# A change to a kernel

A Trainium2 kernel in raw Bass. Each change is traced through the code before it is run; then its result is given, and at the end why.

## The inputs

The reference program's inputs, by name, type and shape:

~~~text
x: float32 [8, 512, 256]
ctx_1024: float32 [8, 512, 256]
mask_BxSxS2_if1: int32 [8, 512, 512]
L0_ffn_gate_w: float32 [8, 256]
L0_ffn_gate_up_proj: float32 [8, 2048, 256]
L0_ffn_down_proj: float32 [8, 256, 1024]
L1_xattn_Wq: float32 [256, 256]
L1_xattn_bq: float32 [256]
L1_xattn_Wk: float32 [256, 256]
L1_xattn_bk: float32 [256]
L1_xattn_Wv: float32 [256, 256]
L1_xattn_bv: float32 [256]
L1_xattn_Wo: float32 [256, 256]
L1_xattn_bo: float32 [256]
L1_ffn_Wq: float32 [256, 512]
L1_ffn_Wkv: float32 [256, 1024]
L1_ffn_Ws: float32 [256, 8]
L1_ffn_Wo: float32 [8, 64, 256]
L1_ffn_bo: float32 [8, 256]
~~~

## The kernel

This version passes the check below. Parts that the changes do not touch are left out, as marked.

~~~python
from contextlib import ExitStack
import concourse.bass as bass
from concourse import mybir
ALU = mybir.AluOpType
ACT = mybir.ActivationFunctionType
AX = mybir.AxisListType
F32 = mybir.dt.float32
BF16 = mybir.dt.bfloat16
F32R = mybir.dt.float32r
I32 = mybir.dt.int32
U32 = mybir.dt.uint32
P = 128
B, S, D = 8, 512, 256
KC = D // P
TB = S // P
NT = B * TB
E, F = 8, 1024
FC = F // P
TOPK = 2
XT = 2 * P
MAXT = NT * TOPK * P // XT + E - 1
EPS = 1e-5
HEADS, DK = 16, 16
G, HG = 4, 4
SH, SDK, STOP = 8, 64, 3
# ... lines 26 to 29 left out
    def sb(self, name, shape, dt=F32):
        return self.ctx.enter_context(self.nc.sbuf_tensor(f"{self.tag}_{name}", shape, dt))
    def ps(self, name, shape, dt=F32):
        return self.ctx.enter_context(self.nc.psum_tensor(f"{self.tag}_{name}", shape, dt))
    def sem(self, name):
        self.sems.append(self.ctx.enter_context(self.nc.semaphore(f"{self.tag}_{name}")))
        return self.sems[-1]
# ... lines 37 to 66 left out
        mv = m.sb("mv", [P, NT, 2])
        std = m.sb("std", [P, NT])
        rstd = m.sb("rstd", [P, NT])
# ... lines 70 to 76 left out
        qk = m.sb("qk", [P, KC, 1])
        ex = m.sb("ex", [P, KC, S])
        at = m.sb("at", [P, 2, KC, S])
        negmax = m.sb("negmax", [P, KC * B])
# ... lines 81 to 84 left out
        wk, wv, bk = m.sb("wk", [P, KC, D]), m.sb("wv", [P, KC, D]), m.sb("bk", [P, KC])
# ... lines 86 to 134 left out
            def rest(b, c):
                pe.wait_ge(kh_ready, b * KC + c + 1)
                pe.matmul(kv[c][:, :], minus[:, :], kp[:, b % 2, 0, c, :], start=False, stop=True, skip_group_check=True).then_inc(kl_full, 1)
# ... lines 138 to 265 left out
            def add(b, par):
                dve.wait_ge(att_ready, b + 1)
                dve.tensor_tensor(x[:, bass.ds(b * TB, TB), :], att[par][:, :, :], x[:, bass.ds(b * TB, TB), :], ALU.add).then_inc(x_added, 1)
                dve.wait_ge(x_added, b + 3)
                for i in range(TB):
                    dve.bn_stats(stats[:, bass.ds(b * TB + i, 1), :], x[:, bass.ds(b * TB + i, 1), :]).then_inc(st2_done, 1)
# ... lines 272 to 290 left out
    for w, part in blocks:
        last = pool.tensor_tensor(part[:, 0, :].rearrange("p (t n) -> p t n", n=P), w.rearrange("p (t n) -> p t n", n=P),
                                  ones[:, :].rearrange("p (a n) -> p a n", a=1).to_broadcast([P, 4, P]), ALU.mult)
    last.then_inc(heads_done, 1)
    pool.wait_ge(heads_done, e + 1)
    for w, part in blocks:
        last = pool.tensor_tensor(part[:, 1, :], w, part[:, 0, :].bitcast(F32), ALU.subtract)
# ... lines 298 to 301 left out
        mv = m.sb("mv", [P, NT, 2])
        std, rstd, eps = m.sb("std", [P, NT]), m.sb("rstd", [P, NT]), m.sb("eps", [P, 1])
        zeros = m.sb("zeros", [P, 4 * D])
        gateT = m.sb("gateT", [P, KC, E])
        xt = m.sb("xt", [P, 2, KC, P])
# ... lines 307 to 328 left out
        xn_ready, xtp_ready, xt_ready, lg_ready, lg_out = (m.sem("xn_ready"), m.sem("xtp_ready"), m.sem("xt_ready"),
                                                           m.sem("lg_ready"), m.sem("lg_out"))
# ... lines 331 to 455 left out
def experts(nc, io, rows, outs, ident, ones, tile_at, bias, flag, raw, parts, w_in, heads_done, w_ready, done_sems):
    with ExitStack() as ctx:
        m = Names(nc, ctx, "ex")
        gu_p, dn_p = parts
        H = XT // P
        xin = m.sb("xin", [P, H, D])
        xp = m.sb("xp", [P, 2, KC, XT], F32R)
# ... lines 463 to 477 left out
        x_in, xtp_ready, xh_ready, xl_ready, g_ready, s_ready, u_ready, h_ready, hh_ready, hl_ready, yp_ready, y_ready, stored = (
            m.sem(n) for n in ("x_in", "xtp_ready", "xh_ready", "xl_ready", "g_ready", "s_ready", "u_ready", "h_ready",
                               "hh_ready", "hl_ready", "yp_ready", "y_ready", "stored"))
        block = ctx.enter_context(nc.Block())
        Q = FC // 2
        PIECES = B * S // P
# ... lines 484 to 545 left out
            def head():
                act.copy(xp[:, 0, :, :], xtp[:, :, :]).then_inc(xh_ready, 1)
# ... lines 548 to 584 left out
            def low(n, q):
                dve.wait_ge(hh_ready, n)
                dve.tensor_tensor(hp[:, 1, 2 * q:2 * q + 2, :], h[:, 2 * q:2 * q + 2, :], hp[:, 0, 2 * q:2 * q + 2, :].bitcast(F32),
                                  ALU.subtract).then_inc(hl_ready, 1)
# ... lines 589 to 611 left out
def cross_attention(nc, io, outs, x, weight, place, ident, ones, bias, flag, q_d, k_d, v_d, weights, w_in):
    with ExitStack() as ctx:
        m = Names(nc, ctx, "ca")
        HALF, RM = P // 2, 3 * DK
        wq, wo, bq, bv, bo = (weights[n] for n in ("wq", "wo", "bq", "bv", "bo"))
# ... lines 617 to 622 left out
        st6, mv, rstd, wk1 = m.sb("st6", [P, TB, 6]), m.sb("mv", [P, TB, 2]), m.sb("rstd", [P, TB]), m.sb("wk1", [P, 5, TB])
        xn, xT = m.sb("xn", [P, TB, D]), m.sb("xT", [P, KC, S])
# ... lines 625 to 631 left out
        negmax = m.sb("negmax", [P, 2, 2, 2, TB])
        zrow = m.sb("zrow", [2, S])
        mfull, mrow = m.sb("mfull", [HG * TB, P]), m.sb("mrow", [HG * TB, 2, P], F32R)
        pr = m.sb("pr", [P, 2, HG, S])
        vw = m.sb("vw", [P, G, TB, HG, 32])
# ... lines 637 to 640 left out
        st = [m.ps(f"st{i}", [P, S]) for i in range(2)]
        av, misc = m.ps("av", [P, S]), m.ps("misc", [P, S])
        set_up, set_late, bvb_ready = m.sem("set_up"), m.sem("set_late"), m.sem("bvb_ready")
# ... lines 644 to 651 left out
        stack_in = [m.sem(f"stack_in{g}") for g in range(G)]
        na_full, max_done, st_full, exp_done = m.sem("na_full"), m.sem("max_done"), m.sem("st_full"), m.sem("exp_done")
        mh_ready, ml_ready, m_in = m.sem("mh_ready"), m.sem("ml_ready"), m.sem("m_in")
        av_done, av_free = m.sem("av_done"), m.sem("av_free")
        rec_ready, bo_added = m.sem("rec_ready"), m.sem("bo_added")
        misc_full, misc_free = m.sem("misc_full"), m.sem("misc_free")
        block = ctx.enter_context(nc.Block())
        SETUP = 3 + 2 * G
        LOAD = 16 * 14
        SLOTS, RUNS = TB * HG, TB * HG // 2
        JOBS = [("m", 0, 0), ("n0", 0, 3), ("t0", 0, 5), ("xT0", 0, 6), ("t1", 0, 7),
                ("m", 1, 0), ("xT1", 1, 1), ("n1", 1, 3), ("o0", 1, 5), ("rv", 1, 7),
                ("m", 2, 0), ("o1", 2, 1), ("n2", 2, 3), ("q0", 2, 5),
                ("m", 3, 0), ("n3", 3, 3), ("q1", 3, 5)]
        LAST = ["n0", "t0", "t1", "o0", "o1"]
        FIRST = [("bo", 0, None), ("rv", 0, None), ("xT0", 0, None), ("xT1", 0, None), ("q0", 0, None), ("q1", 0, None), ("xT0", 1, 2), ("xT1", 1, 3),
                 ("rv", 1, 5), ("m", 0, 7), ("q0", 1, 11), ("q1", 1, 13)]
        AHEAD = 3
        nj, nf = len(JOBS), len(FIRST)
        def jobs_at(g, r):
            return [(n, j[0]) for n, j in enumerate(JOBS) if j[1:] == (g, r)]
# ... lines 673 to 677 left out
        def _(sp):
# ... lines 679 to 696 left out
            def load_q(g, b):
                for j in range(2):
                    for r in range(3):
                        lo = j * HALF + r * DK
# ... lines 701 to 746 left out
        def _(pe):
            def bank_free(n):
                if not (isinstance(n, int) and n == 0):
                    pe.wait_ge(misc_free, n)
            def max_rows(n, a, par):
                bank_free(n)
                pe.wait_ge(max_done, a * RUNS + RUNS + 2)
                pe.transpose(misc[0:HG * TB, 0:P], negmax[:, par, :, :, :].rearrange("p j i t -> p (j i t)"), ident[:, :]).then_inc(misc_full, 1)
            def output(n, c):
                bank_free(n)
                for t in range(2):
                    tok = (2 * c + t) * P
                    for i in range(KC):
                        last = pe.matmul(misc[:, t * D:(t + 1) * D], outT[:, i, tok:tok + P], wo[:, i, :], start=(i == 0), stop=(i == KC - 1))
                last.then_inc(misc_full, 1)
# ... lines 762 to 791 left out
            def score_a(g, b, s, a, masked):
# ... lines 793 to 806 left out
            def score_b(g, b, s, u, masked):
                t, i, j = s // HG, s % 2, s // 2 % 2
                rows = slice(j * HALF, (j + 1) * HALF)
                if s == 0:
                    pe.wait_ge(m_in, u * 64 + 64)
                pe.wait_ge(exp_done, u * SLOTS + s + 1)
                if masked:
                    pe.matmul(st[i][:, :], ident16[:, :], nbT[:, b % 3, t, :], start=True, stop=False)
                pe.matmul(st[i][:, :], k_stack[g][rows, i, t * P:(t + 1) * P], q_stack[g][rows, i, :],
                          start=not masked, stop=True).then_inc(st_full, 1)
# ... lines 817 to 821 left out
            def all_units(masked):
# ... lines 823 to 832 left out
                with pe.Fori(0, B) as b:
                    for g in range(G):
                        u = b * G + g
                        for r in range(RUNS):
# ... lines 837 to 849 left out
                            for n, name in jobs_at(g, r):
                                job = b * nj + (nf + n)
# ... lines 852 to 998 left out
        def _(dve):
# ... lines 1000 to 1037 left out
            def maximum(g, r, a):
                dve.wait_ge(na_full, a * RUNS + r + 1)
                dve.tensor_reduce(negmax[:, g % 2, 1 - r % 2, :, r // 2], na[r % 2][:, :, :], AX.X, ALU.max, negate=True).then_inc(max_done, 1)
# ... lines 1041 to 1128 left out
            with dve.Fori(B - AHEAD, B) as b:
                units(b, False)
            for n, name in enumerate(LAST, B * nj + nf):
# ... lines 1132 to 1138 stand in the diff
        xt = m.sb("xt", [P, KC, B * S])
        ws = m.sb("ws", [P, KC, SH])
        sig, top, topf = m.sb("sig", [P, NT, SH]), m.sb("top", [P, NT, 8]), m.sb("topf", [P, NT, 8])
        topi = m.sb("topi", [P, NT, 8], U32)
        hot = m.sb("hot", [P, STOP, NT, SH])
        kept = m.sb("kept", [P, 2, NT, SH])
# ... lines 1145 to 1150 stand in the diff
        ws_in_s, xn_ready, xtp_ready, xt_ready, lg_ready, sig_ready, step = (
            m.sem(n) for n in ("ws_in", "xn_ready", "xtp_ready", "xt_ready", "lg_ready", "sig_ready", "step"))
        gate_ready, gtp_ready, gT_ready, stored = (m.sem(n) for n in ("gate_ready", "gtp_ready", "gT_ready", "stored"))
        st6, std, eps = m.sb("st6", [P, NT, 6]), m.sb("std", [P, NT]), m.sb("eps", [P, 1])
# ... lines 1155 to 1179 stand in the diff
                pe.wait_ge(xt_ready, t + 1)
                for c in range(KC):
                    last = pe.matmul(lg[:, t, :], xt[:, c, t * P:(t + 1) * P], ws[:, c, :], start=(c == 0), stop=(c == KC - 1))
# ... lines 1183 to 1195 left out
            for b in range(B):
                if b >= 2:
                    pe.wait_ge(gT_ready, b - 1)
                for t in range(TB):
                    last = pe.transpose(gtp[b % 2][:, t * P:(t + 1) * P], gate[:, b * TB + t, :], ident[:, :])
                last.then_inc(gtp_ready, 1)
        @block.scalar
        def _(act):
# ... lines 1204 to 1209 stand in the diff
                    b = t // TB
                    act.wait_ge(stats_ready, b + 1)
                    act.activation(std[:, b * TB:(b + 1) * TB], mv[:, b * TB:(b + 1) * TB, 1], ACT.Sqrt, bias=eps[:, 0:1]).then_inc(std_ready, 1)
# ... lines 1213 to 1222 left out
        def _(dve):
# ... lines 1224 to 1263 left out
            dve.tensor_tensor(gate[:, :, :], sig[:, :, :], kept[:, 1, :, :], ALU.mult).then_inc(gate_ready, 1)
            for b in range(B):
                n_b = slice(b * S, (b + 1) * S)
                dve.wait_ge(gT_ready, b + 1)
# ... lines 1268 to 1288 stand in the diff
        rec, factor = m.sb("rec", [P, S]), m.sb("factor", [P, S])
        outT = m.sb("outT", [P, C, S])
        tick, tock = m.sb("tick", [P, 1]), m.sb("tock", [P, 1])
        na = [m.ps(f"na{i}", [P, S]) for i in range(2)]
        st = [m.ps(f"st{i}", [P, 2, S]) for i in range(2)]
        av, misc = m.ps("av", [P, S]), m.ps("misc", [P, S])
        set_up, sel_set, sel_in = m.sem("set_up"), m.sem("sel_set"), m.sem("sel_in")
        xT_in, gT_in = m.sem("xT_in"), m.sem("gT_in")
        head_ready = m.sem("head_ready")
        stack_in = [m.sem(f"stack_in{c}") for c in range(C)]
        na_full, max_done, st_full, exp_done = m.sem("na_full"), m.sem("max_done"), m.sem("st_full"), m.sem("exp_done")
        mh_ready, ml_ready = m.sem("mh_ready"), m.sem("ml_ready")
        av_done, av_free, acc_done, outT_ready = m.sem("av_done"), m.sem("av_free"), m.sem("acc_done"), m.sem("outT_ready")
        rec_ready, factor_ready = m.sem("rec_ready"), m.sem("factor_ready")
# ... lines 1303 to 1334 stand in the diff
                        sp.dma_start(dst[c][lo:lo + H, h, :].bitcast(F32), part[name][h * H:(h + 1) * H, :].bitcast(F32)).then_inc(stack_in[c], 16)
            def load_stacks(c, nq):
                sp.wait_ge(misc_free, nq + 1)
                stack(c, ((q1, 0, "qh"), (q1, H, "ql"), (q2, 0, "qh")))
                sp.dma_start(q2[c][H:H + 2, :, :].bitcast(F32), zrow[:, :].rearrange("p (a n) -> p a n", a=1).to_broadcast([2, 2, S])).then_inc(stack_in[c], 16)
                sp.wait_ge(misc_free, nq + 2)
# ... lines 1341 to 1365 stand in the diff
            sp.wait_ge(out_done, 16 * (B + 1))
            for c in range(C):
                sp.wait_ge(stack_in[c], LOAD * (B + 1 if c < 3 else B))
            sp.wait_ge(xT_in, 16 * (B + 1))
            sp.wait_ge(gT_in, 32 * B)
        @block.tensor
        def _(pe):
            def bank_free(n):
                if not (isinstance(n, int) and n == 0):
                    pe.wait_ge(misc_free, n)
            def max_rows(n, a, par, h):
# ... lines 1377 to 1400 stand in the diff
                for h in range(2):
                    last = pe.matmul(misc[h * H:(h + 1) * H, :], ones[:, 0:H], acc[:, h, :], start=True, stop=True, skip_group_check=True)
                last.then_inc(misc_full, 1)
# ... lines 1404 to 1421 stand in the diff
                    pe.wait_ge(stack_in[c], b * LOAD + LOAD)
                pe.wait_ge(max_done, a * SLOTS + (s + 1))
                pe.matmul(na[s % 2][:, :], q1[c][:, h, t * P:(t + 1) * P], k1[c][:, h, :], start=True, stop=False)
                pe.matmul(na[s % 2][:, :], q2[c][:, h, t * P:(t + 1) * P], k2[c][:, h, :], start=False, stop=True).then_inc(na_full, 1)
            def score_b(c, s, u):
                t, h = s // 2, s % 2
                if h == 0:
                    pe.wait_ge(exp_done, u * TB + (t + 1))
                out = st[t % 2][:, h, :]
                pe.matmul(out, k1[c][:, h, t * P:(t + 1) * P], q1[c][:, h, :], start=True, stop=False)
                last = pe.matmul(out, k2[c][:, h, t * P:(t + 1) * P], q2[c][:, h, :], start=False, stop=True)
                if h:
                    last.then_inc(st_full, 1)
            def values(c, t):
                for h in range(2):
                    last = pe.matmul(av[h * H:(h + 1) * H, :], vw[:, c, t, h * H:(h + 1) * H], pr[:, t, h, :],
                                     start=(t == 0), stop=(t == TB - 1), skip_group_check=True)
                last.then_inc(av_done, 1)
# ... lines 1440 to 1446 stand in the diff
                for s in range(SLOTS):
                    score_a(a, 0, s, a)
# ... lines 1449 to 1491 stand in the diff
                act.wait_ge(misc_full, n + 1)
# ... lines 1493 to 1501 stand in the diff
                act.copy(sumS[:, :], misc[:, :]).then_inc(misc_free, 1)
            def take(u):
                act.wait_ge(av_done, u * TB + 4)
                act.wait_ge(outT_ready, u + 1)
                act.copy(avs[:, :], av[:, :]).then_inc(av_free, 1)
            def m_out(n, c, h):
                act.wait_ge(misc_full, n + 1)
# ... lines 1509 to 1544 stand in the diff
        def _(pool):
# ... lines 1546 to 1552 stand in the diff
            pool.wait_ge(sel_set, 1)
            pool.affine_select(out=sel[:, :], in_=sel[:, :], compare_op=ALU.is_ge, fill=0.0,
                               base=0, pattern=[[1, SH * H]], channel_multiplier=-H).then_inc(sel_set, 1)
            pool.wait_ge(sel_set, 2)
            pool.affine_select(out=sel[:, :], in_=sel[:, :], compare_op=ALU.is_ge, fill=0.0,
                               base=H - 1, pattern=[[-1, SH * H]], channel_multiplier=H).then_inc(sel_set, 1)
            def gated(c, u):
# ... lines 1560 to 1568 stand in the diff
                    for t in (2, 3):
                        pool.wait_ge(exp_done, u * TB + (t + 3))
                        pool.wait_ge(acc_done, u * 3 + (t + 2))
                        pool.tensor_tensor(acc[:, :, :], acc[:, :, :], pr[:, t, :, :], ALU.add).then_inc(acc_done, 1)
                        if t == 2:
                            gated((g - 1) % C, u)
            gated(C - 1, B * C)
        @block.vector
        def _(dve):
# ... lines 1578 to 1589 stand in the diff
            def reciprocal(n, u, i):
                dve.wait_ge(misc_free, n + 1)
                half = slice(i * S // 2, (i + 1) * S // 2)
                dve.reciprocal(rec[:, half], sumS[:, half]).then_inc(rec_ready, 1)
            def gate(n, u):
                dve.wait_ge(misc_full, n + 1)
                dve.wait_ge(rec_ready, u * 2 + 4)
                dve.wait_ge(outT_ready, u + 1)
                dve.tensor_tensor(factor[:, :], misc[:, :], rec[:, :], ALU.mult).then_inc(factor_ready, 1)
                dve.wait_ge(factor_ready, u + 1)
                dve.memset(tick[:, :], 0.0).then_inc(misc_free, 1)
            def add(n, i, b):
                dve.wait_ge(misc_full, n + 1)
                t = b * TB + 2 * i
                tiles = x[:, t:t + 2, :] if isinstance(b, int) else x[:, bass.ds(t, 2), :]
                dve.tensor_tensor(tiles, misc[:, :].rearrange("p (t n) -> p t n", t=2), tiles, ALU.add).then_inc(misc_free, 1)
            for c in range(C):
                dve.memset(k2[c][H:P, :, :].bitcast(F32), 1.0).then_inc(set_up, 1)
                dve.memset(q2[c][H:P, :, :].bitcast(F32), 0.0).then_inc(set_up, 1)
# ... lines 1609 to 1614 stand in the diff
                dve.memset(rec[:, i:i + 1], 0.0).then_inc(rec_ready, 1)
            dve.wait_ge(max_done, 2)
            dve.wait_ge(exp_done, 2)
# ... lines 1618 to 1644 stand in the diff
            for i in range(2):
                add(last_job(f"o{i}"), i, B - 1)
            dve.wait_ge(misc_free, last_job("o1") + 1)
def build(nc, io):
    with ExitStack() as ctx:
        m = Names(nc, ctx, "all")
        ident, before, ones = m.sb("ident", [P, P]), m.sb("before", [P, P]), m.sb("ones", [P, P])
        iota8 = m.sb("iota8", [P, E])
        x = m.sb("x", [P, NT, D])
        stats = m.sb("stats", [P, NT, 6])
        mv, rstd = m.sb("mv", [P, NT, 2]), m.sb("rstd", [P, NT])
# ... lines 1656 to 1659 left out
        rows = nc.dram_tensor("expert_rows", ((MAXT + 1) * XT, D), F32).ap()
        outs = nc.dram_tensor("expert_outs", (MAXT * XT, D), F32).ap()
        bias = nc.dram_tensor("mask_bias", (2 * B * S, S), BF16).ap()
# ... lines 1663 to 1670 stand in the diff
            w = Names(nc, c2, "moe")
            raw = (w.sb("gu_raw", [P, KC, 2 * F]), w.sb("dn_raw", [P, FC, D]))
            parts = ([w.sb(f"gu_p{i}", [P, 2, KC, 2 * F], F32R) for i in range(2)],
                     [w.sb(f"dn_p{i}", [P, 2, FC, D], F32R) for i in range(2)])
            w_in, heads_done, w_ready = w.sem("w_in"), w.sem("heads_done"), w.sem("w_ready")
# ... lines 1676 to 1678 left out
            experts(nc, io, rows, outs, ident, ones, tile_at, bias, flag, raw, parts, w_in, heads_done, w_ready, done_sems)
        with ExitStack() as c2:
            w = Names(nc, c2, "cross")
            weights = {"wq": w.sb("wq", [P, KC, D]), "wo": w.sb("wo", [P, KC, D]), "bq": w.sb("bq", [P, KC]), "bv": w.sb("bv", [P, KC]), "bo": w.sb("bo", [P, D])}
# ... lines 1683 to 1693 stand in the diff
    return {
        "x": f(np.reshape(a["x"], (B * S, D))),
# ... lines 1696 to 1709 left out
def kernel(**inputs):
# ... lines 1711 to 1715 left out
    io = {name: nc.dram_tensor(name, v.shape, mybir.dt.from_np(v.dtype), kind="ExternalInput").ap() for name, v in arrays.items()}
    io["out"] = nc.dram_tensor("out", (B * S, D), F32, kind="ExternalOutput").ap()
# ... lines 1718 to 1720 left out
~~~

## The check

Each version is built for the chip and then run in the instruction-level simulator with its race detector on. The run must end, and the outputs must be finite and agree with the reference within bounds. A version can fail by a data race, a semaphore race, a deadlock, NaN or inf, wrong values, a read of memory that it has not written, or a refusal by the build. The simulator fills memory that was never written with NaN and refuses most reads of bytes that still belong to an earlier tile.

## Change 1, to the kernel above

~~~diff
--- before.py
+++ after.py
@@ -1132,7 +1132,7 @@
                 if name[0] != "t":
                     evacuate(n, name, None, B * G + 1, B - 1, B + 1)
             dve.wait_ge(misc_free, B * nj + nf + len(LAST))
-def self_gates(nc, io, x, mv, rstd, ident, iota8, xT_d, gT_d, weights):
+def self_gates(nc, io, x, mv, rstd, ident, iota8, xT_d, gT_d, weights, wo, bo3):
     with ExitStack() as ctx:
         m = Names(nc, ctx, "sg")
         xn = m.sb("xn", [P, 4, D])
@@ -1145,6 +1145,9 @@
         gate = m.sb("gate", [P, NT, SH])
         gT = m.sb("gT", [SH, B * S])
         gh, gl = m.sb("gh", [SH, B * S], F32R), m.sb("gl", [SH, B * S], F32R)
+        raw = {n: m.sb("raw_" + n, [P, KC, SH * SDK]) for n in weights}
+        bo, boh, bol = m.sb("bo", [SH, D]), m.sb("boh", [SH, D], F32R), m.sb("bol", [SH, D], F32R)
+        xp = m.sb("xp", [P, 2, 2, KC, S], F32R)
         xtp = [m.ps(f"xtp{i}", [P, KC, P]) for i in range(2)]
         lg = m.ps("lg", [P, NT, SH])
         gtp = [m.ps(f"gtp{i}", [SH, S]) for i in range(2)]
@@ -1155,25 +1158,46 @@
         st_ready, stats_ready, std_ready, rstd_ready, eps_set, w_in = (
             m.sem(n) for n in ("st_ready", "stats_ready", "std_ready", "rstd_ready", "eps_set", "w_in"))
         gh_ready, gl_ready = m.sem("gh_ready"), m.sem("gl_ready")
+        xh_ready, xl_ready, wh_ready, wl_ready, bo_put = (m.sem(n) for n in ("xh_ready", "xl_ready", "wh_ready", "wl_ready", "bo_put"))
+        x_put = [m.sem(f"x_put{i}") for i in range(2)]
         block = ctx.enter_context(nc.Block())
         @block.gpsimd
         def _(pool):
-            for w, name in weights[:-1]:
-                pool.dma_start(w[:, :, :], io[name].rearrange("(c p) n -> p c n", p=P)).then_inc(w_in, 16)
-            w, name = weights[-1]
-            pool.dma_start(w[:, :], io[name]).then_inc(w_in, 16)
-            pool.wait_ge(w_in, 16 * len(weights))
+            for n in weights:
+                pool.dma_start(raw[n][:, :, :], io[n].rearrange("(c p) n -> p c n", p=P)).then_inc(w_in, 16)
+            pool.dma_start(bo[:, :], io["sbo"]).then_inc(w_in, 16)
+            pool.dma_start(wo[:, :, :], io["sWo"].rearrange("(c p) n -> p c n", p=P)).then_inc(w_in, 16)
+            pool.memset(bo3[:, :].bitcast(F32), 0.0).then_inc(wl_ready, 1)
+            def low(b):
+                pool.wait_ge(xh_ready, b + 1)
+                pool.tensor_tensor(xp[:, b % 2, 1, :, :], xt[:, :, b * S:(b + 1) * S], xp[:, b % 2, 0, :, :].bitcast(F32), ALU.subtract).then_inc(xl_ready, 1)
+            for b in range(2):
+                low(b)
+            for i, n in enumerate(weights):
+                pool.wait_ge(wh_ready, i + 1)
+                pool.tensor_tensor(weights[n][:, 1, :, :], raw[n][:, :, :], weights[n][:, 0, :, :].bitcast(F32), ALU.subtract).then_inc(wl_ready, 1)
+                low(b + 1 + i)
+            pool.wait_ge(wh_ready, 4)
+            pool.tensor_tensor(bol[:, :], bo[:, :], boh[:, :].bitcast(F32), ALU.subtract).then_inc(wl_ready, 1)
+            for b in range(5, B):
+                low(b)
+            pool.wait_ge(w_in, 16 * 5)
         @block.sync
         def _(sp):
             sp.dma_start(ws[:, :, :], io["sWs"].rearrange("(c p) e -> p c e", p=P)).then_inc(ws_in_s, 16)
             for b in range(B):
-                sp.wait_ge(xt_ready, (b + 1) * TB)
-                sp.dma_start(xT_d.rearrange("(c p) n -> p c n", p=P)[:, :, b * S:(b + 1) * S], xt[:, :, b * S:(b + 1) * S]).then_inc(stored, 16)
+                sp.wait_ge(xl_ready, b + 1)
+                sp.dma_start(xT_d.rearrange("(r c p) n -> p r c n", r=2, p=P)[:, :, :, b * S:(b + 1) * S], xp[:, b % 2, :, :, :].bitcast(F32)).then_inc(x_put[b % 2], 16)
+            sp.wait_ge(wl_ready, 5)
+            for lo, part in ((0, boh), (SH, boh), (2 * SH, bol)):
+                sp.dma_start(bo3[lo:lo + SH, :].bitcast(F32), part[:, :].bitcast(F32)).then_inc(bo_put, 16)
             sp.wait_ge(gl_ready, B)
-            sp.dma_start(gT_d[0:SH, :], gT[:, :]).then_inc(stored, 16)
-            sp.dma_start(gT_d[SH:2 * SH, :], gh[:, :].bitcast(F32)).then_inc(stored, 16)
-            sp.dma_start(gT_d[2 * SH:3 * SH, :], gl[:, :].bitcast(F32)).then_inc(stored, 16)
-            sp.wait_ge(stored, 16 * (B + 3))
+            sp.dma_start(gT_d[0:SH, :], gh[:, :].bitcast(F32)).then_inc(stored, 16)
+            sp.dma_start(gT_d[SH:2 * SH, :], gl[:, :].bitcast(F32)).then_inc(stored, 16)
+            sp.wait_ge(stored, 16 * 2)
+            sp.wait_ge(bo_put, 16 * 3)
+            for i in range(2):
+                sp.wait_ge(x_put[i], 16 * (B // 2))
         @block.tensor
         def _(pe):
             def gate_tile(t):
@@ -1204,6 +1228,17 @@
             def copy_out(t):
                 act.wait_ge(xtp_ready, t + 1)
                 act.copy(xt[:, :, t * P:(t + 1) * P], xtp[t % 2][:, :, :]).then_inc(xt_ready, 1)
+                if t % TB == TB - 1:
+                    b = t // TB
+                    act.wait_ge(xt_ready, t + 1)
+                    if b >= 2:
+                        act.wait_ge(x_put[b % 2], 16 * (b // 2))
+                    act.copy(xp[:, b % 2, 0, :, :], xt[:, :, b * S:(b + 1) * S]).then_inc(xh_ready, 1)
+                    if b == 1:
+                        act.wait_ge(w_in, 16 * 5)
+                        for n in weights:
+                            act.copy(weights[n][:, 0, :, :], raw[n][:, :, :]).then_inc(wh_ready, 1)
+                        act.copy(boh[:, :], bo[:, :]).then_inc(wh_ready, 1)
             act.wait_ge(eps_set, 1)
             for t in range(NT):
                 if t % TB == 0:
@@ -1268,21 +1303,22 @@
                 dve.tensor_copy(gh[:, n_b], gT[:, n_b]).then_inc(gh_ready, 1)
                 dve.wait_ge(gh_ready, b + 1)
                 dve.tensor_tensor(gl[:, n_b], gT[:, n_b], gh[:, n_b].bitcast(F32), ALU.subtract).then_inc(gl_ready, 1)
-def self_attention(nc, io, x, ident, ones, xT_d, gT_d, wq, wk, wv, wo, bo):
+def self_attention(nc, io, x, ident, ones, xT_d, gT_d, weights, wo, bo3):
     with ExitStack() as ctx:
         m = Names(nc, ctx, "sa")
         C = SH // 2
         H = SDK
         sel = m.sb("sel", [SH, SH * H])
-        sel2 = m.sb("sel2", [2 * SH, SH * H], F32R)
-        gparts = m.sb("gparts", [2 * SH, S], F32R)
-        xT, gT = m.sb("xT", [P, KC, S]), m.sb("gT", [SH, S])
+        sel2 = m.sb("sel2", [P, SH * H], F32R)
+        gparts = m.sb("gparts", [P, S], F32R)
+        identr = m.sb("identr", [P, P], F32R)
+        xT = m.sb("xT", [P, 2, KC, S], F32R)
         part = {n: m.sb(n, [P, S], F32R) for n in ("qh", "ql", "kh", "kl")}
         q1, q2, k1, k2 = ([m.sb(f"{n}_{c}", [P, 2, S], F32R) for c in range(C)] for n in ("q1", "q2", "k1", "k2"))
         zrow = m.sb("zrow", [2, S])
         vw = m.sb("vw", [P, C, TB, P])
         negmax = m.sb("negmax", [P, 2, 2, TB])
-        parts = m.sb("parts", [P, 2, 2, TB, 2])
+        parts = m.sb("parts", [P, 2, 2, TB, P], F32R)
         pr = m.sb("pr", [P, TB, 2, S])
         acc = m.sb("acc", [P, 2, S])
         avs, sumS = m.sb("avs", [P, S]), m.sb("sumS", [P, S])
@@ -1303,32 +1339,30 @@
         misc_full, misc_free = m.sem("misc_full"), m.sem("misc_free")
         out_done = m.sem("out_done")
         block = ctx.enter_context(nc.Block())
-        SETUP = 5 + 3 * C
+        SETUP = 7 + 3 * C
         out = io["out"].rearrange("(t p) d -> p t d", p=P)
         SLOTS = 2 * TB
         LOAD = 16 * 13
         JOBS = []
         for g in range(C):
-            if g == 1:
-                JOBS += [("q", g, 0, 1), ("k", g, 1, 1), ("sum", g, 2, 1), ("o0", g, 2, 1), ("v", g, 3, 1), ("o1", g, 4, 1)]
-            else:
-                JOBS += [("q", g, 0, 1), ("k", g, 1, 1), ("sum", g, 2, 1), ("v", g, 3, 1)]
-            JOBS += [("m0", g, 4, 1), ("m1", g, 5, 1), ("gate", g, 6, 1)]
-        FIRST = ["q", "k", "v"] * 3 + ["m0", "m1"]
+            JOBS += {0: [("q", 0, 0), ("k", 0, 2), ("v2a", 0, 4), ("sum", 0, 5), ("v2b", 0, 6), ("m0", 0, 7), ("m1", 0, 9), ("gate", 0, 10)],
+                     1: [("q", 1, 0), ("k", 1, 2), ("o0", 1, 4), ("sum", 1, 5), ("o1", 1, 6), ("m0", 1, 7), ("m1", 1, 9), ("gate", 1, 10)],
+                     2: [("q", 2, 0), ("k", 2, 2), ("v0a", 2, 4), ("sum", 2, 5), ("m0", 2, 6), ("m1", 2, 7), ("gate", 2, 9)],
+                     3: [("q", 3, 0), ("k", 3, 2), ("v0b", 3, 4), ("sum", 3, 5), ("m0", 3, 6), ("m1", 3, 7), ("gate", 3, 9)]}[g]
+        FIRST = ["q", "k"] * 3 + ["v0a", "v0b", "m0", "m1"]
         LAST = ["sum", "gate", "o0", "o1"]
+        TERMS = ((0, 0), (0, 1), (1, 0))
         nj, nf = len(JOBS), len(FIRST)
         def job(b, g, name):
             return b * nj + (nf + next(n for n, j in enumerate(JOBS) if j[0] == name and j[1] == g))
-        def jobs_at(g, s):
-            return [j[0] for j in JOBS if j[1:3] == (g, s)]
-        def pieces_at(g, s):
-            return [(j[0], s - j[2] + j[3] - 1, j[3]) for j in JOBS if j[1] == g and 0 <= j[2] - s < j[3]]
+        def jobs_at(g, p):
+            return [j[0] for j in JOBS if j[1:] == (g, p)]
         def last_job(name):
             return B * nj + nf + LAST.index(name)
         @block.sync
         def _(sp):
             def load_x(n):
-                sp.dma_start(xT[:, :, :], xT_d.rearrange("(c p) n -> p c n", p=P)[:, :, bass.ds(n, S)]).then_inc(xT_in, 16)
+                sp.dma_start(xT[:, :, :, :].bitcast(F32), xT_d.rearrange("(r c p) n -> p r c n", r=2, p=P)[:, :, :, bass.ds(n, S)]).then_inc(xT_in, 16)
             def stack(c, pairs):
                 for dst, lo, name in pairs:
                     for h in range(2):
@@ -1341,25 +1375,25 @@
                 stack(c, ((k1, 0, "kh"), (k1, H, "kh"), (k2, 0, "kl")))
             load_x(0)
             sp.wait_ge(sel_set, 3)
+            sp.wait_ge(set_up, SETUP)
             for i in range(2):
                 sp.dma_start(sel2[i * SH:(i + 1) * SH, :].bitcast(F32), sel[:, :]).then_inc(sel_in, 16)
-            sp.wait_ge(set_up, SETUP)
             for c in range(3):
-                load_stacks(c, 3 * c)
+                load_stacks(c, 2 * c)
             with sp.Fori(0, B) as b:
                 for g in range(C):
                     u = b * C + g
                     load_stacks((g + 3) % C, job(b, g, "q"))
                     if g == 0:
                         after = sp.snap(((b + 1) % B) * S)
-                        sp.wait_ge(misc_full, job(b, g, "v") + 1)
+                        sp.wait_ge(misc_full, job(b, g, "v2b") + 1)
                         load_x(after)
                     if g == 2:
                         sp.dma_start(out[:, bass.ds(((b + (B - 1)) % B) * TB, TB), :], x[:, bass.ds(((b + (B - 1)) % B) * TB, TB), :]).then_inc(out_done, 16)
                     if g == 1:
                         sp.wait_ge(misc_full, job(b, g, "o1") + 1)
-                        sp.dma_start(gT[:, :], gT_d[0:SH, bass.ds(b * S, S)]).then_inc(gT_in, 16)
-                        sp.dma_start(gparts[:, :].bitcast(F32), gT_d[SH:3 * SH, bass.ds(b * S, S)]).then_inc(gT_in, 16)
+                        sp.dma_start(gparts[0:2 * SH, :].bitcast(F32), gT_d[0:2 * SH, bass.ds(b * S, S)]).then_inc(gT_in, 16)
+                        sp.dma_start(gparts[2 * SH:3 * SH, :].bitcast(F32), gT_d[0:SH, bass.ds(b * S, S)]).then_inc(gT_in, 16)
             sp.wait_ge(misc_free, last_job("o1") + 1)
             sp.wait_ge(out_done, 16 * B)
             sp.dma_start(out[:, (B - 1) * TB:, :], x[:, (B - 1) * TB:, :]).then_inc(out_done, 16)
@@ -1377,24 +1411,27 @@
                 bank_free(n)
                 pe.wait_ge(ml_ready, a * 2 + (h + 1))
                 for t in range(TB):
-                    last = pe.matmul(misc[H:H + 2, t * P:(t + 1) * P], parts[:, par, h, t, :], ident[:, :], start=True, stop=True)
+                    last = pe.matmul(misc[:, t * P:(t + 1) * P], parts[:, par, h, t, :], identr[:, :], start=True, stop=True)
                 last.then_inc(misc_full, 1)
-            def project(n, name, c, b, piece=0, count=1):
-                if piece == 0:
-                    bank_free(n)
+            def project(n, name, c, b):
+                bank_free(n)
+                if name[0] == "v":
+                    c0, lo = int(name[1]), "ab".index(name[2]) * 2
+                    for t in range(2):
+                        tok = (lo + t) * P
+                        for i in range(KC):
+                            for wr, xr in TERMS:
+                                last = pe.matmul(misc[:, t * D:(t + 1) * D], xT[:, xr, i, tok:tok + P], weights["sWv"][:, wr, i, c0 * P:(c0 + 2) * P],
+                                                 start=(i == 0 and (wr, xr) == TERMS[0]), stop=(i == KC - 1 and (wr, xr) == TERMS[-1]))
+                else:
                     if name == "q":
                         pe.wait_ge(xT_in, b * 16 + 16)
-                if name == "v":
-                    for t in range(piece * TB // count, (piece + 1) * TB // count):
-                        for i in range(KC):
-                            last = pe.matmul(misc[:, t * P:(t + 1) * P], xT[:, i, t * P:(t + 1) * P], wv[:, i, c * P:(c + 1) * P],
-                                             start=(i == 0), stop=(i == KC - 1))
-                else:
-                    w = wq if name == "q" else wk
-                    for i in range(piece * KC // count, (piece + 1) * KC // count):
-                        last = pe.matmul(misc[:, :], w[:, i, c * P:(c + 1) * P], xT[:, i, :], start=(i == 0), stop=(i == KC - 1))
-                if piece == count - 1:
-                    last.then_inc(misc_full, 1)
+                    w = weights["sWq" if name == "q" else "sWk"]
+                    for i in range(KC):
+                        for wr, xr in TERMS:
+                            last = pe.matmul(misc[:, :], w[:, wr, i, c * P:(c + 1) * P], xT[:, xr, i, :],
+                                             start=(i == 0 and (wr, xr) == TERMS[0]), stop=(i == KC - 1 and (wr, xr) == TERMS[-1]))
+                last.then_inc(misc_full, 1)
             def sums(n, u):
                 bank_free(n)
                 pe.wait_ge(acc_done, u * 3 + 3)
@@ -1404,18 +1441,16 @@
             def gates(n, c):
                 bank_free(n)
                 pe.matmul(misc[:, :], sel2[:, c * P:(c + 1) * P], gparts[:, :], start=True, stop=True).then_inc(misc_full, 1)
-            def output(n, b, i, pieces):
-                if 0 in pieces:
-                    bank_free(n)
-                    pe.wait_ge(outT_ready, b * C + 2)
-                for t in pieces:
+            def output(n, b, i):
+                bank_free(n)
+                pe.wait_ge(outT_ready, b * C + 2)
+                for t in range(2):
                     tok = (2 * i + t) * P
                     out = misc[:, t * D:(t + 1) * D]
                     for c in range(C):
                         pe.matmul(out, outT[:, c, tok:tok + P], wo[:, c, :], start=(c == 0), stop=False)
-                    last = pe.matmul(out, gT[:, tok:tok + P], bo[:, :], start=False, stop=True)
-                if 1 in pieces:
-                    last.then_inc(misc_full, 1)
+                    last = pe.matmul(out, gparts[:, tok:tok + P], bo3[:, :], start=False, stop=True)
+                last.then_inc(misc_full, 1)
             def score_a(c, b, s, a):
                 h, t = s // TB, s % TB
                 if s == 0:
@@ -1440,7 +1475,7 @@
             pe.wait_ge(set_up, SETUP)
             pe.wait_ge(sel_in, 32)
             for n, name in enumerate(FIRST[:-2]):
-                project(n, name, n // 3, 0)
+                project(n, name, n // 2, 0)
             for t in range(TB - 1):
                 values(C - 1, t)
             for a in range(2):
@@ -1449,43 +1484,50 @@
                 if a == 0:
                     for h in range(2):
                         max_rows(nf - 2 + h, 0, 0, h)
+            def jobs(g, p, b):
+                u = b * C + g
+                for name in jobs_at(g, p):
+                    n = job(b, g, name)
+                    if name[0] == "m":
+                        max_rows(n, u + 1, (g + 1) % 2, int(name[1]))
+                    elif name == "sum":
+                        sums(n, u)
+                    elif name == "gate":
+                        if g == 1:
+                            pe.wait_ge(gT_in, b * 32 + 32)
+                        gates(n, (g - 1) % C)
+                    elif name[0] == "o":
+                        output(n, b, int(name[1]))
+                    else:
+                        project(n, name, (g + 3) % C, b if g == 0 else b + 1)
             with pe.Fori(0, B) as b:
                 for g in range(C):
                     u = b * C + g
-                    for s in range(SLOTS):
-                        if s == 0:
+                    for r in range(TB):
+                        if r == 0:
                             pe.wait_ge(misc_free, b * nj + (nf if g == 0 else nf + next(n for n, j in enumerate(JOBS) if j[:2] == ("m1", g - 1)) + 1))
-                        score_b(g, s, u)
-                        score_a((g + 2) % C, b if g < 2 else b + 1, s, u + 2)
-                        if s == 1:
+                        for s in (2 * r, 2 * r + 1):
+                            score_b(g, s, u)
+                        jobs(g, 3 * r, b)
+                        for s in (2 * r, 2 * r + 1):
+                            score_a((g + 2) % C, b if g < 2 else b + 1, s, u + 2)
+                        jobs(g, 3 * r + 1, b)
+                        if r == 0:
                             pe.wait_ge(exp_done, u * TB + 2)
                             values((g - 1) % C, TB - 1)
-                        if s >= 3 and s % 2:
-                            t = s // 2 - 1
+                        else:
+                            t = r - 1
                             pe.wait_ge(exp_done, u * TB + (t + 3))
                             if t == 0:
                                 pe.wait_ge(av_free, u + 1)
                             values(g, t)
-                        for name, piece, count in pieces_at(g, s):
-                            n = job(b, g, name)
-                            if name[0] == "m":
-                                max_rows(n, u + 1, (g + 1) % 2, int(name[1]))
-                            elif name == "sum":
-                                sums(n, u)
-                            elif name == "gate":
-                                if g == 1:
-                                    pe.wait_ge(gT_in, b * 32 + 32)
-                                gates(n, (g - 1) % C)
-                            elif name[0] == "o":
-                                output(n, b, int(name[1]), (0, 1) if count == 1 else (piece,))
-                            else:
-                                project(n, name, (g + 3) % C, b if g == 0 else b + 1, piece, count)
+                        jobs(g, 3 * r + 2, b)
             pe.wait_ge(exp_done, B * C * TB + 2)
             values(C - 1, TB - 1)
             sums(last_job("sum"), B * C)
             gates(last_job("gate"), C - 1)
             for i in range(2):
-                output(last_job(f"o{i}"), B, i, (0, 1))
+                output(last_job(f"o{i}"), B, i)
         @block.scalar
         def _(act):
             def head(n, name, k, prev):
@@ -1493,9 +1535,11 @@
                 if prev is not None:
                     act.wait_ge(*prev)
                 act.copy(part[name + "h"][:, :], misc[:, :]).then_inc(head_ready, 1)
-            def v_out(n, c):
+            def v_out(n, name):
+                c0, lo = int(name[1]), "ab".index(name[2]) * 2
                 act.wait_ge(misc_full, n + 1)
-                act.copy(vw[:, c, :, :], misc[:, :].rearrange("p (t n) -> p t n", n=P)).then_inc(misc_free, 1)
+                act.copy(vw[:, c0:c0 + 2, lo:lo + 2, :].rearrange("p c t n -> p t c n"),
+                         misc[:, :].rearrange("p (t c n) -> p t c n", t=2, n=P)).then_inc(misc_free, 1)
             def sum_out(n, u):
                 act.wait_ge(misc_full, n + 1)
                 act.wait_ge(rec_ready, u * 2 + 2)
@@ -1509,36 +1553,38 @@
                 act.copy(q2[c][H:H + 2, h, :], misc[H:H + 2, :]).then_inc(misc_free, 1)
             act.wait_ge(set_up, SETUP)
             for n, name in enumerate(FIRST[:-2]):
-                c = n // 3
-                if name == "v":
-                    v_out(n, c)
+                c = n // 2
+                if name[0] == "v":
+                    v_out(n, name)
                 else:
                     head(n, name, None, (stack_in[c - 1], LOAD) if c else None)
             for h in range(2):
                 m_out(nf - 2 + h, 0, h)
             act.activation(tock[:, :], ident[:, 0:1], ACT.Exp)
+            def jobs(g, p, b):
+                for name in jobs_at(g, p):
+                    n = job(b, g, name)
+                    if name == "sum":
+                        sum_out(n, b * C + g)
+                    elif name in "qk":
+                        head(n, name, None, (stack_in[(g + 2) % C], b * LOAD + (2 * LOAD if g >= 2 else LOAD)))
+                    elif name[0] == "v":
+                        v_out(n, name)
+                    elif name[0] == "m":
+                        m_out(n, (g + 1) % C, int(name[1]))
             with act.Fori(0, B) as b:
                 for g in range(C):
                     u = b * C + g
-                    for s in range(SLOTS):
-                        if s % 2:
-                            t = s // 2
-                            act.wait_ge(st_full, u * TB + (t + 1))
-                            act.wait_ge(av_done, u * TB + (t + 1))
-                            act.wait_ge(acc_done, u * 3 + max(t, 1))
-                            act.activation(pr[:, t, :, :], st[t % 2][:, :, :], ACT.Exp, scale=H ** -0.5).then_inc(exp_done, 1)
-                        if s == 2:
+                    for r in range(TB):
+                        act.wait_ge(st_full, u * TB + (r + 1))
+                        act.wait_ge(av_done, u * TB + (r + 1))
+                        act.wait_ge(acc_done, u * 3 + max(r, 1))
+                        act.activation(pr[:, r, :, :], st[r % 2][:, :, :], ACT.Exp, scale=H ** -0.5).then_inc(exp_done, 1)
+                        jobs(g, 3 * r, b)
+                        jobs(g, 3 * r + 1, b)
+                        if r == 0:
                             take(u)
-                        for name in jobs_at(g, s):
-                            n = job(b, g, name)
-                            if name == "sum":
-                                sum_out(n, u)
-                            elif name in "qk":
-                                head(n, name, None, (stack_in[(g + 2) % C], b * LOAD + (2 * LOAD if g >= 2 else LOAD)))
-                            elif name == "v":
-                                v_out(n, (g + 3) % C)
-                            elif name[0] == "m":
-                                m_out(n, (g + 1) % C, int(name[1]))
+                        jobs(g, 3 * r + 2, b)
             take(B * C)
             sum_out(last_job("sum"), B * C)
         @block.gpsimd
@@ -1546,7 +1592,8 @@
             pool.memset(pr[:, :, :, :], 1.0).then_inc(set_up, 1)
             pool.memset(vw[:, :, :, :], 0.0).then_inc(set_up, 1)
             pool.memset(outT[:, :, :], 0.0).then_inc(outT_ready, 1)
-            pool.memset(gT[:, :], 0.0).then_inc(set_up, 1)
+            pool.memset(parts[:, :, :, :, :].bitcast(F32), 0.0).then_inc(set_up, 1)
+            pool.memset(sel2[:, :].bitcast(F32), 0.0).then_inc(set_up, 1)
             for i in range(3):
                 pool.memset(acc[:, :, i * P:(i + 1) * P] if i < 2 else acc[:, :, 2 * P:S], 1.0).then_inc(acc_done, 1)
             pool.memset(sel[:, :], 1.0).then_inc(sel_set, 1)
@@ -1560,9 +1607,19 @@
                 pool.wait_ge(factor_ready, u + 1)
                 pool.wait_ge(av_free, u + 1)
                 pool.tensor_tensor(outT[:, c, :], avs[:, :], factor[:, :], ALU.mult).then_inc(outT_ready, 1)
+            def split_max(a, par, h):
+                pool.wait_ge(max_done, a * SLOTS + (h * TB + TB + 2))
+                pool.tensor_tensor(parts[:, par, h, :, H], negmax[:, par, h, :], ones[:, 0:TB], ALU.mult).then_inc(mh_ready, 1)
+                pool.wait_ge(mh_ready, a * 2 + (h + 1))
+                pool.tensor_tensor(parts[:, par, h, :, H + 1], negmax[:, par, h, :], parts[:, par, h, :, H].bitcast(F32), ALU.subtract).then_inc(ml_ready, 1)
+            pool.wait_ge(set_up, SETUP)
+            for h in range(2):
+                split_max(0, 0, h)
             with pool.Fori(0, B) as b:
                 for g in range(C):
                     u = b * C + g
+                    for h in range(2):
+                        split_max(u + 1, (g + 1) % 2, h)
                     pool.wait_ge(misc_full, job(b, g, "sum") + 1)
                     pool.wait_ge(exp_done, u * TB + 4)
                     pool.tensor_tensor(acc[:, :, :], pr[:, 0, :, :], pr[:, 1, :, :], ALU.add).then_inc(acc_done, 1)
@@ -1578,12 +1635,9 @@
             def maximum(par, s, a):
                 dve.wait_ge(na_full, a * SLOTS + (s + 1))
                 h, t = s // TB, s % TB
+                if h == 0 and t == 0 and not (isinstance(a, int) and a < 2):
+                    dve.wait_ge(ml_ready, a * 2 - 2)
                 dve.tensor_reduce(negmax[:, par, h, t:t + 1], na[s % 2][:, :], AX.X, ALU.max, negate=True).then_inc(max_done, 1)
-                if t == TB - 1:
-                    dve.wait_ge(max_done, a * SLOTS + (s + 3))
-                    dve.tensor_copy(parts[:, par, h, :, 0].bitcast(F32R), negmax[:, par, h, :]).then_inc(mh_ready, 1)
-                    dve.wait_ge(mh_ready, a * 2 + (h + 1))
-                    dve.tensor_tensor(parts[:, par, h, :, 1].bitcast(F32R), negmax[:, par, h, :], parts[:, par, h, :, 0], ALU.subtract).then_inc(ml_ready, 1)
             def rest(n, name, k):
                 dve.wait_ge(head_ready, k + 1)
                 dve.tensor_tensor(part[name + "l"][:, :], misc[:, :], part[name + "h"][:, :].bitcast(F32), ALU.subtract).then_inc(misc_free, 1)
@@ -1609,6 +1663,7 @@
                 dve.memset(q1[c][H:P, 0, 0:1].bitcast(F32), 0.0).then_inc(set_up, 1)
             dve.memset(zrow[:, :], 0.0).then_inc(set_up, 1)
             dve.memset(gparts[:, :].bitcast(F32), 0.0).then_inc(set_up, 1)
+            dve.tensor_copy(identr[:, :], ident[:, :]).then_inc(set_up, 1)
             for i in range(2):
                 dve.memset(negmax[:, i, 0, 0:1], 0.0).then_inc(max_done, 1)
                 dve.memset(factor[:, i:i + 1], 0.0).then_inc(exp_done, 1)
@@ -1618,27 +1673,33 @@
             dve.wait_ge(rec_ready, 2)
             k = 0
             for n, name in enumerate(FIRST[:-2]):
-                if name != "v":
+                if name in "qk":
                     rest(n, name, k)
                     k += 1
             for a in range(2):
                 for s in range(SLOTS):
                     maximum(a, s, a)
+            def jobs(g, p, b):
+                u = b * C + g
+                for name in jobs_at(g, p):
+                    n = job(b, g, name)
+                    if name in "qk":
+                        rest(n, name, u * 2 + (6 + "qk".index(name)))
+                    elif name == "gate":
+                        gate(n, u)
+                    elif name[0] == "o":
+                        add(n, int(name[1]), (b + (B - 1)) % B)
             with dve.Fori(0, B) as b:
                 for g in range(C):
                     u = b * C + g
-                    for s in range(SLOTS):
-                        maximum(g % 2, s, u + 2)
-                        if s in (3, 4):
-                            reciprocal(job(b, g, "sum"), u, s - 3)
-                        for name in jobs_at(g, s):
-                            n = job(b, g, name)
-                            if name in "qk":
-                                rest(n, name, u * 2 + (6 + "qk".index(name)))
-                            elif name == "gate":
-                                gate(n, u)
-                            elif name[0] == "o":
-                                add(n, int(name[1]), (b + (B - 1)) % B)
+                    for r in range(TB):
+                        jobs(g, 3 * r, b)
+                        for s in (2 * r, 2 * r + 1):
+                            maximum(g % 2, s, u + 2)
+                            if r == 2:
+                                reciprocal(job(b, g, "sum"), u, s - 2 * r)
+                        jobs(g, 3 * r + 1, b)
+                        jobs(g, 3 * r + 2, b)
             for i in range(2):
                 reciprocal(last_job("sum"), B * C, i)
             gate(last_job("gate"), B * C)
@@ -1663,8 +1724,8 @@
         q_d = nc.dram_tensor("cross_q", ((B + 2) * 2 * D, S), F32).ap()
         k_d = nc.dram_tensor("cross_k", (B * 2 * D, S), F32).ap()
         v_d = nc.dram_tensor("cross_v", (B * P, G * TB * HG * 32), F32).ap()
-        xT_d = nc.dram_tensor("normed_T", (D, B * S), F32).ap()
-        gT_d = nc.dram_tensor("gates_T", (3 * SH, B * S), F32).ap()
+        xT_d = nc.dram_tensor("normed_T", (2 * D, B * S), F32).ap()
+        gT_d = nc.dram_tensor("gates_T", (2 * SH, B * S), F32).ap()
         done_sems = constants(nc, ident, before, ones, iota8)
         done_sems += feature_attention(nc, io, io["x"], io["ctxT"], x, stats, ident, k_d, v_d)
         with ExitStack() as c2:
@@ -1683,11 +1744,10 @@
             cross_attention(nc, io, outs, x, weight, place, ident, ones, bias, flag, q_d, k_d, v_d, weights, w.sem("w_in"))
         with ExitStack() as c2:
             w = Names(nc, c2, "self")
-            wq, wk, wv = (w.sb(n, [P, KC, SH * SDK]) for n in ("wq", "wk", "wv"))
-            wo, bo = w.sb("wo", [P, SH * SDK // P, D]), w.sb("bo", [SH, D])
-            self_gates(nc, io, x, mv, rstd, ident, iota8, xT_d, gT_d,
-                       ((wq, "sWq"), (wk, "sWk"), (wv, "sWv"), (wo, "sWo"), (bo, "sbo")))
-            self_attention(nc, io, x, ident, ones, xT_d, gT_d, wq, wk, wv, wo, bo)
+            weights = {n: w.sb(n, [P, 2, KC, SH * SDK], F32R) for n in ("sWq", "sWk", "sWv")}
+            wo, bo3 = w.sb("wo", [P, SH * SDK // P, D]), w.sb("bo3", [P, D], F32R)
+            self_gates(nc, io, x, mv, rstd, ident, iota8, xT_d, gT_d, weights, wo, bo3)
+            self_attention(nc, io, x, ident, ones, xT_d, gT_d, weights, wo, bo3)
 def layout(a):
     import numpy as np
     f = lambda v: np.ascontiguousarray(v)
~~~

### Trace

1. The hunks in order.
   - `self_gates` takes `wo, bo3`. It adds `raw` (three [P,2,512]), `bo/boh/bol`, `xp` [P,2,2,KC,S], and semaphores `xh_ready, xl_ready, wh_ready, wl_ready, bo_put, x_put[2]`.
   - Its pool, sync and scalar blocks split weights, x and bias into F32R parts. `xT_d` becomes 2*D rows and `gT_d` 2*SH.
   - `self_attention` widens `sel2`, `gparts`, `xT`, `parts`, adds `identr`, drops `gT`, and sets `SETUP = 7 + 3 * C`.
   - `JOBS`, `FIRST` and the per-engine loops move from 8 slots to 12 periods. V is projected two heads-pairs at a time.
   - `split_max` moves from vector to pool, and `maximum` gains a wait on `ml_ready`.
   - `build` allocates F32R `weights` and `bo3`.

2. `self_gates`, pool against scalar. Pool runs `low(0)`, `low(1)`, then for i=0..2 a weight and `low(b + 1 + i)` with b left at 1: 2, 3, 4. `range(5, B)` gives 5..7, so all eight run. Could act and pool block each other? At t=7 act issues the four copies that raise `wh_ready`, before it reaches b=2. For b=2 it waits `x_put[0] >= 16`, which needs only `low(0)`. For b=4 it needs 32, hence `low(2)`, which follows `wh_ready >= 1`. No cycle.

3. Reuse of `xp`. Half b%2 is rewritten by act only after `act.wait_ge(x_put[b % 2], 16 * (b // 2))`, and pool writes row 1 only after `xh_ready >= b + 1`. One DMA is in flight per `x_put` semaphore, and the end value 16*4 matches four DMAs each. Act reads `xt` after `act.wait_ge(xt_ready, t + 1)`. Closed.

4. Weights and bias. Five DMAs share `w_in`, but only the total 80 is waited. Pool reads `raw` and `bo` after `wh_ready`, which act raises after that wait. `wl_ready` reaches 5 as memset + 3 weights + `bol`; SP waits 5 before writing rows 0:24 of `bo3`, so the memset and both parts precede it. Rows are boh, boh, bol against `gparts` rows gh, gl, gh: the three intended products.

5. `SETUP`. Pool raises `set_up` for `pr`, `vw`, `parts`, `sel2`: 4. Vector raises 3 per c, plus `zrow`, `gparts`, `identr`: 3. The total is 7 + 3*4 = 19. SP now waits it before the `sel2` DMAs, so the memset cannot overwrite them. Unused rows of `sel2`, `gparts` and `bo3` are zero, so the K=128 matmuls read no unwritten byte.

6. Space in the attention phase, bytes per partition.
   - `build`: 3*512 + 32 + 32768 + 768 + 256 + 128 = 35488. Weights are 3*8192 + 4096 + 1024 = 29696. Subtotal 65184.
   - `sel, sel2, gparts` 6144, `identr` 512, `xT` 8192, `part` 8192, stacks 16*4096 = 65536, `zrow` 2048, `vw` 8192, `negmax` 64, `parts` 8192, `pr` 16384, `acc` 4096, `avs/sumS` 4096, `rec/factor` 4096, `outT` 8192, `tick/tock` 8: 143944.
   - Sum 209128. The Trainium skill's SBUF page gives about 208 KiB usable, leaving about 3,700 bytes. Four `build` lines are left out; what they allocate cannot be formed, so this remains an open risk. The visible gates phase sums lower, near 194000.

7. Job order against `misc`. Periods rise within each g: g=0 0,2,4,5,6,7,9,10; g=1 the same; g=2 and 3 0,2,4,5,6,7,9. So nj=30 and nf=10, and PE issue order equals list order. Each job raises `misc_full` once and `misc_free` once: q/k by `rest`, v by `v_out`, m by `m_out`, sum by `sum_out`, gate by `tick`, o by `add`. `load_stacks(c, 2 * c)` matches q at 2c and k at 2c+1; in the loop k directly follows q.

8. `xT` reuse. At g=0 the old tokens are last read by `v2b`, and SP waits `job(b, g, "v2b") + 1` before `load_x`. At g=1, q waits `xT_in >= (b+1)*16 + 16`, the second load for b=0. `v0a` at g=2 and `v0b` at g=3 follow that q on PE. The end count 16*(B+1) fits.

9. Does `v_out` overwrite `vw` still in use? `v0a` and `v0b` write c=0,1 at g=2,3 period 4. The last reader is `values(1, 3)` at g=2, r=0, earlier on PE. `v2a/v2b` write c=2,3 at g=0 from period 4, after `values(3, 3)` at r=0. Act waits `misc_full`; the TensorE page of the Trainium skill says matmuls complete in program order, so those reads are over. New data is covered by the `misc_free` wait at r==0. The rearranged copy puts (t, c, n) onto `misc[:, t*256 + c*128 + n]`, agreeing with `project`.

10. `split_max`. For a=0, h=0 pool waits `max_done >= 6`: two initial plus four maxima. For h=1, 10. Vector may overwrite `negmax[par]` at a only after `ml_ready >= 2a - 2`, exactly both halves of a-2. For `parts[par]`, the reader of a-2 is two units back; pool's `max_done` wait for a implies `score_a(a)` finished on PE, issued after that `max_rows`. The low part waits `mh_ready`, as it reads the head that the Pool operation before it writes. All operands are SBUF, legal for pool.

11. Does that wait cycle? Vector at unit u, s=0, needs `split_max(u)`, which pool runs at the head of unit u-1; that needs maxima of a=u, done by vector in unit u-2. At start a=0 and a=1 carry no wait, and PE's `max_rows` for nf-2 needs only a=0. Pool at the last unit uses a=32, which vector has produced (a reaches 33). No cycle.

12. `max_rows` output. `parts[:, par, h, t, :]` is 128 columns, nonzero at H and H+1, against `identr`: rows 64 and 65 receive the head and rest. `m_out` copies `misc[H:H + 2, :]`. Values agree.

13. `gparts` is now read by both `gates` and `output`. SP rewrites it after `misc_full` of `o1`, which covers the g=0 gate too; the g=1 gate waits `gT_in >= b*32 + 32`. For b=0, o0/o1 see zeros. `gated` at g=1 writes `outT[0]` only after the gate job, period 10, behind o1 at 6.

14. Loop orders at u. PE r=1 `values(g, 0)` needs `av_free`, given by `take(u)` in act r=0; `take` needs `av_done u*4 + 4`, raised by PE at r=0. The sum sits at period 5 and the reciprocals at r=2, with indices 0 and 1. `exp` r=3 needs `acc_done 3u + 3`, already met by unit u-1. `score_b` t needs `exp` t-2. Nothing waits on a later item of its own queue.

15. Accumulation groups. `project` starts at (i=0, term 0) and stops at (i=1, term 2); in the v jobs the two column groups run one after the other, so the second start clears no open group. `output` mixes fp32 and F32R matmuls in one group; the Trainium skill does not forbid it.

16. Weighing. No trace yields a fault. The riskiest new access is vector's rewrite of `negmax` while pool reads it, closed by `dve.wait_ge(ml_ready, a * 2 - 2)`. Residual risk is the margin of about 3,700 bytes with four unseen allocation lines. The forecast is a pass.

Verdict before the run: it passes the check (chance of passing: 80 in 100).

### Result

The version passed the check. It also gave the right result on a Trainium2 chip.

## Why change 1 passed

A near version failed with a semaphore race:

~~~text
SemaphoreRace: Activation (I-9787) waits for semaphore $249 sa_set_up >= 18, which can be met by Pool (I-10117) (incremented it to 1), Pool (I-10118) (incremented it to 2), DVE (I-10355) (incremented it to 3), DVE (I-10356) (incremented it to 4), Pool (I-10120) (incremented it to 5), DVE (I-10357) (incremented it to 6), Pool (I-10121) (incremented it to 7), DVE (I-10358) (incremented it to 8), DVE (I-10359) (incremented it to 9), DVE (I-10360) (incremented it to 10), DVE (I-10361) (incremented it to 11), DVE (I-10362) (incremented it to 12), DVE (I-10363) (incremented it to 13), DVE (I-10364) (incremented it to 14), DVE (I-10365) (incremented it to 15), DVE (I-10366) (incremented it to 16),  [cut]
~~~

From that version to this one:

~~~diff
--- before.py
+++ after.py
@@ -1340,5 +1340,5 @@
         out_done = m.sem("out_done")
         block = ctx.enter_context(nc.Block())
-        SETUP = 6 + 3 * C
+        SETUP = 7 + 3 * C
         out = io["out"].rearrange("(t p) d -> p t d", p=P)
         SLOTS = 2 * TB
~~~

The easiest place to break is the shared count `set_up`, since the change alters its contributors. The passing kernel had three Pool memsets (`pr`, `vw`, `gT`), three DVE memsets per c and two more, `zrow` and `gparts`: 3 + 12 + 2 = 17 = `5 + 3 * C`. The change drops `gT` and adds `parts`, `sel2` and `identr`, which gives Pool 4 and DVE 15, 19 in all. `SETUP = 7 + 3 * C` is 19, so `act.wait_ge(set_up, SETUP)` can be met only when every increment has arrived.

With `6 + 3 * C` the value is 18. The message names the Activation wait for `sa_set_up >= 18` and lists Pool and DVE as sources. Its printed part holds 4 Pool and 12 DVE increments; the rest is cut. Pool and DVE run unordered, so two different sets of 18 of the 19 could satisfy the wait, with either engine's last write still missing: likely `sel2` on Pool or `identr` on DVE.

The rule behind the message: a wait is refused when an increment that it did not count is ordered neither after the wait nor after the increments that it counted, and can stand in for one of them, so that two different sets could satisfy the wait. Equality with the full total removes the choice. The same constant also holds back SP's DMAs into `sel2` until Pool's memset of it is done. The chip run passed too.

The trace in hindsight. The forecast was right. Step 5 decided it: it recounted Pool's four increments and the vector engine's twelve plus three, and matched 19 to `SETUP`. Step 6 rested partly on left-out lines of `build`; the result settles that the space fits. Step 15 allowed fp32 and F32R in one group; the build accepted it, and the simulator and chip results were right. Step 16 ranked the `negmax` rewrite as riskiest, while the near version shows `set_up` breaking by one.

To carry over. When a change adds or removes initial writes that increment one shared set-up semaphore from two engines, recount every increment and check that the waited constant equals the full total, since a constant one short lets the last write of either engine be missing.
